# A change to a kernel

A Trainium2 kernel in raw Bass. Each change is traced through the code before it is run; then its result is given, and at the end why.

## The inputs

From the reference program:

~~~python
kernel_name = 'mk_xattn_ffn_d2_seqx_r8_2553f0'
~~~

The reference program's inputs, by name, type and shape:

~~~text
x: float32 [16, 64, 256]
ctx_512: float32 [16, 64, 64]
L0_ffn_router_w: float32 [8, 256]
L0_ffn_gate_w: float32 [8, 512, 256]
L0_ffn_up_w: float32 [8, 512, 256]
L0_ffn_down_w: float32 [8, 256, 512]
L1_xattn_Wq: float32 [2048, 256]
L1_xattn_w_kc_q: float32 [16, 128, 192]
L1_xattn_w_kc_kv: float32 [16, 128, 64]
L1_xattn_W_qr: float32 [16, 192, 64]
L1_xattn_W_kr: float32 [16, 64, 64]
L1_xattn_Wo: float32 [256, 2048]
L1_ffn_weight: float32 [256, 256]
L1_ffn_scale: float32 [256]
L1_ffn_expert_masks: float32 [32, 256, 256]
L1_ffn_router_w: float32 [32, 256]
~~~

## The kernel

This version passes the check below. Parts that the changes do not touch are left out, as marked.

~~~python
from contextlib import ExitStack
import numpy as np
import concourse.bass as bass
from concourse import mybir
F32, F32R, BF16, I32, U32 = mybir.dt.float32, mybir.dt.float32r, mybir.dt.bfloat16, mybir.dt.int32, mybir.dt.uint32
ALU, ACT, AX = mybir.AluOpType, mybir.ActivationFunctionType, mybir.AxisListType
P = 128
NT = 8
H = 256
S = 64
NPAIR = 16
NKV = 8
# ... lines 13 to 17 left out
NE = 8
FF = 512
NBLK = 24
XROW = 258
# ... lines 22 to 33 left out
C_HEAD, C_HALF, C_IOTA, C_ROW, C_TILE, C_KCOS, C_KSIN, C_QCOS = 0, 2, 4, 132, 133, 144, 208, 272
C_W = C_QCOS + 3 * 2 * S
Q_SCALE = float(np.float32(1.0) / np.sqrt(np.float32(HD)))
class Chain:
    def __init__(self, eng, sem):
        self.eng, self.sem, self.base, self.n = eng, sem, 0, 0
# ... lines 40 to 49 left out
class Routing:
    def __init__(self, sb, s, n_e, n_blk, choices):
        n = choices * NT
        self.n_e, self.n_blk, self.choices = n_e, n_blk, choices
        self.logits = sb(f"logits{s}", [P, NT, n_e])
        self.top = sb(f"top{s}", [P, NT, 8])
        self.top_i = sb(f"top_i{s}", [P, NT, 8], U32)
        self.top_f = sb(f"top_f{s}", [P, NT, choices])
        self.hot = sb(f"hot{s}", [P, choices, NT, n_e])
# ... lines 59 to 65 left out
        self.y_index = sb(f"y_index{s}", [P, n], U32)
        self.at_row = sb(f"at_row{s}", [P, n, P], BF16)
        self.of_block = sb(f"of_block{s}", [P, 3, n, n_blk], BF16)
        self.owner = sb(f"owner{s}", [P, n_blk], U32)
def build(nc, x, ctx_in, cst_in, router_w, gate_w, up_w, down_w, wq, w_kc_q, w_kc_kv, w_qr, w_kr, wo,
          weight, scale, masks, router_d, out):
    with ExitStack() as ctx:
        places = {}
        place = [SBUF_BASE]
        def sb(name, shape, dt=F32):
            n = int(np.prod(shape[1:])) * (2 if dt == BF16 else 4)
            at = place[0]
            place[0] = (at + n + 31) // 32 * 32
            places[name] = at
            return nc.alloc_sbuf_tensor_at(name, shape, dt, offset=at)
        def over(name, base, shape, dt):
            return nc.alloc_sbuf_tensor_at(name, shape, dt, offset=places[base])
        def sem(name):
            return ctx.enter_context(nc.semaphore(name))
# ... lines 85 to 88 left out
        cst = sb("cst", [P, C_W])
# ... lines 90 to 99 left out
        before = sb("before", [P, P], BF16)
# ... lines 101 to 121 left out
        RB = Routing(sb, "_b", NE, NBLK, 2)
        gate = sb("gate", [P, 2, NT])
        below = sb("below", [P, NBLK, NE])
        block_e = sb("block_e", [P, NBLK])
        block_ei = sb("block_ei", [P, NBLK], U32)
        below2 = sb("below2", [P, NBLK, NE])
        block_w = sb("block_w", [P, 2, NBLK])
# ... lines 129 to 144 left out
        mx_rest = sb("mx_rest", [P, 2, 32])
        mx_parts = sb("mx_parts", [P, 3, 32], BF16)
        mxT = [sb(f"mxT{i}", [96, P], BF16) for i in range(2)]
        pT = [sb(f"pT{i}", [P, 512]) for i in range(4)]
        den_rec = sb("den_rec", [P, 32])
        att = sb("att", [P, H])
        place[0] = a_place
        xq32 = sb("xq32", [P, NT, H])
        xrow = sb("xrow", [P, NT, XROW], BF16)
        xg = [sb(f"xg{i}", [P, XROW], BF16) for i in range(4)]
        xgT = [sb(f"xgT{i}", [P, H], BF16) for i in range(2)]
        relu = [sb(f"relu{i}", [P, FF]) for i in range(2)]
        hid = [sb(f"hid{i}", [P, FF]) for i in range(4)]
        hid_q = [sb(f"hid_q{i}", [P, FF], BF16) for i in range(2)]
# ... lines 159 to 164 stand in the diff
        XNT = sb("XNT", [P, 2, NT * P])
        place[0] = b_place
        f_wq = [sb(f"f_wq{i}", [P, 2, H]) for i in range(2)]
        f_kcq = [sb(f"f_kcq{i}", [P, 2, QD]) for i in range(2)]
        f_wo = [sb(f"f_wo{i}", [P, 2, 2 * KD]) for i in range(2)]
        f_kv = [sb(f"f_kv{i}", [P, 2, S]) for i in range(2)]
        f_qr = [sb(f"f_qr{i}", [P, 3, S]) for i in range(2)]
        f_kr = [sb(f"f_kr{i}", [P, S]) for i in range(2)]
        woT = sb("woT", [P, 2, H])
        qrwT = sb("qrwT", [S, 2, 2, QD])
        krT = sb("krT", [S, P])
        AW = [sb(f"AW{i}", [P, 2, 2 * QD]) for i in range(2)]
        MW = [sb(f"MW{i}", [P, 2, 2 * P]) for i in range(2)]
        roped = [sb(f"roped{i}", [P, 2, 512]) for i in range(NUNIT)]
# ... lines 179 to 194 left out
        RD = Routing(sb, "_d", NE_D, NT, 1)
# ... lines 196 to 202 left out
        packed = sb("packed", [P, 2, NPAIR_D // PACK])
        pair_ei = sb("pair_ei", [P, NPAIR_D // PACK], U32)
        pair_bi = sb("pair_bi", [P, NPAIR_D // PACK], U32)
        dg = sb("dg", [P, NT, 2 * H])
        dgT = sb("dgT", [P, NT, 2 * P])
        pT_d = [sb(f"pT_d{i}", [P, 2 * P]) for i in range(4)]
        place[0] = max(place[0], c_end)
        m_raw = [sb(f"m_raw{i}", [P, 4, 2, H]) for i in range(4)]
        w_raw = sb("w_raw", [P, 2, H])
        wT = sb("wT", [P, 2, H])
        rdT = sb("rdT", [P, 2, NE_D])
        o_scale = sb("o_scale", [P, 2])
        rd_raw = sb("rd_raw", [NE_D, H])
# ... lines 216 to 222 stand in the diff
        parts_ready, v_ready = sem("parts_ready"), sem("v_ready")
        turned, k_unturned, q_unturned = sem("turned"), sem("k_unturned"), sem("q_unturned")
        nat_ready, nat_read = sem("nat_ready"), sem("nat_read")
        mx_ready, mx_turned, mxT_ready = sem("mx_ready"), sem("mx_turned"), sem("mxT_ready")
        scores_ready, probs_ready, probs_used = sem("scores_ready"), sem("probs_ready"), sem("probs_used")
        att_read, x1_ready = sem("att_read"), sem("x1_ready")
        dve_chain, pool_chain = sem("dve_chain"), sem("pool_chain")
        raw_loaded = [sem(f"raw_loaded{i}") for i in range(2)]
        raw_used, w_summed, w_total, w_rec_ready, w_scaled = (sem(n) for n in ("raw_used", "w_summed", "w_total", "w_rec_ready", "w_scaled"))
        tern_ready, tern_turned, tern_done = sem("tern_ready"), sem("tern_turned"), sem("tern_done")
        magic_set = sem("magic_set")
        r_loaded, r_turned, r_ready = sem("r_loaded"), sem("r_turned"), sem("r_ready")
        XN_ready, XN_turned, XNT_ready, logits_ready = sem("XN_ready"), sem("XN_turned"), sem("XNT_ready"), sem("logits_ready")
# ... lines 236 to 241 stand in the diff
        h_scale_ready, relu_ready = sem("h_scale_ready"), sem("relu_ready")
        hid_done, hq_ready, h_turned, hT_ready, y_ready, y_copied = (sem(n) for n in ("hid_done", "hq_ready", "h_turned", "hT_ready", "y_ready", "y_copied"))
        y_stored = [sem(f"y_stored{i}") for i in range(2)]
        y_back, x2_ready, XNT_split = [sem(f"y_back{t}") for t in range(NT)], sem("x2_ready"), sem("XNT_split")
        kv_rotated, kv_turned, kvrT_ready = sem("kv_rotated"), sem("kv_turned"), sem("kvrT_ready")
        f_loaded = [sem(f"f_loaded{i}") for i in range(2)]
        A_split = sem("A_split")
        A_ready, A_done, wo_turned, woT_done = (sem(n) for n in ("A_ready", "A_done", "wo_turned", "woT_done"))
        qr_turned, qrwT_done, V_ready, V_done, M_ready, M_done = (sem(n) for n in ("qr_turned", "qrwT_done", "V_ready", "V_done", "M_ready", "M_done"))
        q_ready, roped_ready, keyed, qrT_ready = (sem(n) for n in ("q_ready", "roped_ready", "keyed", "qrT_ready"))
        s_ready, s_less, s_exp, prob_ready = (sem(n) for n in ("s_ready", "s_less", "s_exp", "prob_ready"))
        prob_turned, probT_ready, c_ready, ctxT_ready = (sem(n) for n in ("prob_turned", "probT_ready", "c_ready", "ctxT_ready"))
        o_ready, x3_ready, pe_waited = sem("o_ready"), sem("x3_ready"), sem("pe_waited")
# ... lines 255 to 262 left out
        def row(a, t):
            return a[:, bass.ds(t, 1), :].rearrange("p a d -> p (a d)")
        def inverse_root(dve, link):
            y, (a, b) = rstd[:], (root_tmp[:, i, :] for i in range(2))
            link(dve.tensor_scalar(half_bits[:], var[:].bitcast(I32), 1, None, ALU.arith_shift_right))
            link(dve.tensor_scalar(y.bitcast(I32), half_bits[:], -1.0, float(0x5F3759DF), ALU.mult, ALU.add))
            for _ in range(3):
                link(dve.tensor_tensor(a, y, y, ALU.mult))
                link(dve.scalar_tensor_tensor(b, a, -0.5, var[:], ALU.mult, ALU.mult))
                link(dve.scalar_tensor_tensor(y, b, 1.5, y, ALU.add, ALU.mult))
        def positions(dve, link, R, start, nth, B):
            n = R.choices * NT
            link(dve.tensor_tensor(R.base[:], R.base[:], start[:, None, :].to_broadcast([P, NT, R.n_e]), ALU.add))
            for k in range(R.choices):
                link(dve.tensor_tensor(R.picked[:], R.hot[:, k], R.base[:], ALU.mult))
                link(dve.tensor_reduce(R.pos[:, 0, k * NT:(k + 1) * NT], R.picked[:], AX.X, ALU.add))
            pos, lo, blk = (R.pos[:, i, :] for i in range(3))
            link(dve.tensor_copy(R.pos_i[:], pos))
            link(dve.tensor_scalar(R.pos_i[:], R.pos_i[:], 7, None, ALU.arith_shift_right))
            link(dve.tensor_copy(blk, R.pos_i[:]))
            link(dve.scalar_tensor_tensor(lo, blk, -float(P), pos, ALU.mult, ALU.add))
            link(dve.tensor_copy(R.y_index[:], pos))
            link(dve.tensor_tensor(R.of_block[:, 0], blk[:, :, None].to_broadcast([P, n, R.n_blk]),
                                   cst[:, None, C_IOTA:C_IOTA + R.n_blk].to_broadcast([P, n, R.n_blk]), ALU.is_equal))
            for k in range(R.choices):
                c = slice(k * NT, (k + 1) * NT)
# ... lines 289 to 298 stand in the diff
            for back in range(NT):
                pe.matmul(B[:, back * R.n_e:n], (ones_b if back else before)[:], hot[:, 0:n - back * R.n_e],
                          start=back == 0, stop=back == NT - 1, skip_group_check=True)
            for t in range(NT):
                mm = pe.matmul(B[:, n:n + R.n_e], ones_b[:], hot[:, t * R.n_e:(t + 1) * R.n_e],
                               start=t == 0, stop=t == NT - 1, skip_group_check=True)
            mm.then_inc(counted, 1)
        def sort(pe, R, B, nth):
            pe.wait_ge(spots_ready, nth)
            n = R.choices * NT
# ... lines 309 to 315 stand in the diff
                ins = dve.max(R.top[:, t, :], R.logits[:, t, :])
            link(ins)
            for t in range(NT):
                ins = dve.max_index(R.top_i[:, t, :], R.top[:, t, :], R.logits[:, t, :])
            link(ins)
        def mark(dve, link, R):
            link(dve.tensor_copy(R.top_f[:], R.top_i[:, :, 0:R.choices]))
            for k in range(R.choices):
                link(dve.tensor_tensor(R.hot[:, k], R.top_f[:, :, k:k + 1].to_broadcast([P, NT, R.n_e]),
                                       cst[:, None, C_IOTA:C_IOTA + R.n_e].to_broadcast([P, NT, R.n_e]), ALU.is_equal))
        @block.sync
        def _(sp):
            sp.dma_start(X[:], x.rearrange("(t p) d -> p t d", p=P)).then_inc(x_loaded, 16)
            sp.dma_start(ctxn[:], ctx_in.rearrange("(t p) d -> p t d", p=P)).then_inc(ctx_loaded, 16)
            for g in range(2):
                sp.dma_start(ctx2[64 * g:64 * g + 64], ctx_in.rearrange("(b s) d -> s b d", s=S)).then_inc(ctx_loaded, 16)
            sp.dma_start(cst[:], cst_in).then_inc(ctx_loaded, 16)
            sp.dma_start(r_raw[:], router_w).then_inc(r_loaded, 16)
            with sp.Fori(0, NE // 2) as i:
                for par in range(2):
                    sp.wait_ge(raw_used, 2 * i + par + 1)
                    for m, w in enumerate((gate_w, up_w, down_w)):
                        sp.dma_start(raw[par][:, m, :].rearrange("p (c h) -> p c h", h=w.shape[2]),
                                     w[bass.ds(2 * i + par, 1)].rearrange("a (c p) h -> p (a c) h", p=P)).then_inc(raw_loaded[par], 16)
            def load_fold(u, par):
                for dst, src in ((f_wq, wq.rearrange("(h k) i -> k h i", k=KD)[:, bass.ds(2 * u, 2), :]),
                                 (f_kcq, w_kc_q.rearrange("h k q -> k h q")[:, bass.ds(2 * u, 2), :]),
                                 (f_wo, wo.rearrange("(c o) n -> o c n", o=P)[:, :, bass.ds(2 * KD * u, 2 * KD)]),
                                 (f_kv, w_kc_kv.rearrange("h k d -> k h d")[:, bass.ds(2 * u, 2), :]),
                                 (f_qr, w_qr.rearrange("(u c p) r -> u p c r", c=3, p=P)[bass.ds(u, 1)].rearrange("a p c r -> p (a c) r")),
                                 (f_kr, w_kr[bass.ds(P * u, P), :])):
                    sp.dma_start(dst[par][:], src).then_inc(f_loaded[par], 16)
            sp.wait_ge(tern_ready, 3 * NE)
            for par in range(2):
                load_fold(par, par)
# ... lines 351 to 361 stand in the diff
            with sp.Fori(1, NU // 2) as i:
                for par in range(2):
                    sp.wait_ge(V_ready, 2 * i + par + 1)
                    load_fold(2 * i + par, par)
            def load_masks(g):
                sp.dma_start(m_raw[g % 4][:], masks[4 * g:4 * g + 4].rearrange("e (c p) i -> p e c i", p=P)).then_inc(m_loaded[g % 4], 16)
            for g in range(4):
                load_masks(g)
            for g in range(4, 8):
                sp.wait_ge(m_turned, 4 * (g - 3) + 4)
                load_masks(g)
            rows = n_rows.rearrange("(t p) d -> p t d", p=P)
            sp.wait_ge(x3_ready, NT)
            sp.dma_start(rows[:, :, H:], X[:]).then_inc(n_stored, 16)
            sp.wait_ge(XW_ready, NT)
            sp.dma_start(rows[:, :, 0:H], XN[:]).then_inc(n_stored, 16)
        @block.gpsimd
        def _(pool):
# ... lines 380 to 385 left out
            for g in range(2):
                pool.tensor_tensor(v_all[:, :, :, g, 0:HD], ctx2[:].rearrange("p b (k d) -> p b k d", d=HD),
                                   cst[:, 2 + g:3 + g, None, None].to_broadcast([P, 2 * NT, NKV, HD]), ALU.mult).then_inc(v_all_ready, 1)
                pool.tensor_copy(v_all[:, :, :, g, HD], cst[:, 2 + g:3 + g, None].to_broadcast([P, 2 * NT, NKV])).then_inc(v_all_ready, 1)
# ... lines 390 to 403 left out
            pool.affine_select(out=before_e[:], in_=before_e[:], compare_op=ALU.is_ge, fill=1.0, base=0,
                               pattern=[[-1, NE_D]], channel_multiplier=1).then_inc(bconsts_built, 1)
            link(pool.memset(mask_m[:], 1.0))
            link(pool.memset(mask_m[0:64, P:P + 64], 0.0))
            link(pool.memset(mask_m[64:P, 64:P], 0.0))
            for dst, src in ((kvr2[:], ctx2[:]), (kvr[:, :, 0, :], ctxn[:])):
                n = src.shape[1]
                r = rot[:, 0:n, :]
                cos = cst[:, None, C_KCOS:C_KCOS + S].to_broadcast([P, n, S])
                sin = cst[:, None, C_KSIN:C_KSIN + S].to_broadcast([P, n, S])
                link(pool.tensor_tensor(dst, src, cos, ALU.mult))
                link(pool.tensor_tensor(r[:, :, 0:32], src[:, :, 32:64], sin[:, :, 0:32], ALU.mult))
                link(pool.tensor_tensor(r[:, :, 32:64], src[:, :, 0:32], sin[:, :, 32:64], ALU.mult))
                link(pool.tensor_tensor(dst, dst, r, ALU.add))
# ... lines 418 to 436 stand in the diff
                pool.indirect_dma_start(out=dg[:, b, :], out_offset=None, in_=n_rows,
                                        in_offset=bass.IndirectOffsetOnAxis(ap=RD.owner[:, b:b + 1], axis=0)).then_inc(d_gathered[b], 16)
            pool.wait_ge(z_added, NPAIR_D + 4)
            for b in range(NT):
                pool.indirect_dma_start(out=out, out_offset=bass.IndirectOffsetOnAxis(ap=RD.owner[:, b:b + 1], axis=0),
                                        in_=dg[:, b, H:], in_offset=None).then_inc(out_stored, 16)
            pool.wait_ge(out_stored, 16 * NT)
        @block.tensor
        def _(pe):
            pe.sem_inc(turned, 6)
            pe.sem_inc(scores_ready, 8)
            pe.sem_inc(probs_used, 8)
            pe.sem_inc(tern_turned, 6)
            pe.sem_inc(w_total, 2)
# ... lines 451 to 486 left out
            def turn_weights(e, par, m, after_queries=True):
# ... lines 488 to 492 left out
                B = bank[1 - m % 2].bitcast(BF16)
                for c in range(4 if m < 2 else 2):
                    for k in range(2 if m < 2 else 4):
                        src = tern[par][:, m, (c * 2 + k if m < 2 else c * 4 + k) * P:][:, 0:P]
                        o = k * FF + c * P if m < 2 else k * H + c * P
                        mm = pe.transpose(B[:, o:o + P], src, ident[:])
                mm.then_inc(tern_turned, 1)
            def attend(t, par, units):
                pe.wait_ge(mxT_ready, t + 1)
                for q in units:
                    if q == 0:
                        total(t, par)
                    if q < 4:
                        B = bank[4 + q % 2]
                        pe.wait_ge(probs_ready, 4 * t + q + 1)
                        for j in range(4):
                            for b in range(2):
                                r = 4 * q + j
                                o = B[:, (2 * j + b) * 64:(2 * j + b) * 64 + 64]
# ... lines 512 to 548 left out
            with pe.Fori(0, NT // 2 - 1) as i:
# ... lines 550 to 579 left out
            count(pe, RB, bank[4])
            sort(pe, RB, bank[5], 1)
            pe.wait_ge(block_e_ready, 1)
            pe.wait_ge(owner_ready, 1)
            pe.sem_inc(h_turned, 2)
            def turn_rows(j, q, r):
                pe.wait_ge(gathered[r], 16 * q + 16)
                pe.wait_ge(xgT_ready, j + 1)
                for k in range(2):
                    mm = pe.transpose(bank[0].bitcast(BF16)[:, k * P:(k + 1) * P], xg[r][:, k * P:(k + 1) * P], ident[:])
                mm.then_inc(xg_turned, 1)
            def expert_of(j):
                return pe.value_load(block_ei[0:1, bass.ds(j, 1)], min_val=0, max_val=NE - 1)
            def gate_up(j, par, e):
                pe.wait_ge(xgT_ready, j + 2)
                pe.wait_ge(hid_done, j + 1)
                for k in range(2):
                    for m in range(2):
                        mm = pe.matmul(bank[1 + 2 * m + par][:], xgT[par][:, k * P:(k + 1) * P],
                                       WGU[:, bass.ds(e, 1), k, m, :].rearrange("p a i -> p (a i)"), start=k == 0, stop=k == 1)
# ... lines 600 to 606 left out
            def down(j, par, e):
                pe.wait_ge(hT_ready, j + 2)
                pe.wait_ge(y_copied, j + 1)
                for k in range(4):
                    mm = pe.matmul(bank[6][:, 0:H], hidT[par][:, k * P:(k + 1) * P],
                                   WD[:, bass.ds(e, 1), k, :].rearrange("p a o -> p (a o)"), start=k == 0, stop=k == 3)
# ... lines 613 to 617 left out
            with pe.Fori(0, NBLK // 4 - 1) as i:
# ... lines 619 to 625 left out
            for j in range(NBLK - 4, NBLK):
                e_down = expert_of(j)
                turn_hidden(j, j % 2)
                if j + 3 < NBLK:
                    gate_up(j + 3, (j + 1) % 2, expert_of(j + 3))
                down(j, j % 2, e_down)
            pe.sem_inc(V_ready, 2)
            pe.sem_inc(keyed, 2)
            pe.sem_inc(s_ready, 1)
            pe.sem_inc(c_ready, 1)
            pe.wait_ge(kv_rotated, 1)
            pe.wait_ge(y_copied, NBLK + 1)
# ... lines 638 to 670 left out
            def rotated(u, par):
# ... lines 672 to 683 left out
                def to_keys_outer(g):
                    pe.wait_ge(roped_ready, NUNIT * u + 2 + g + 3)
                    for r in range(2):
                        for h, n, at in ((0, g, 0), (1, 2 + g, 192)):
                            pe.matmul(bank[2 + g][h * S:(h + 1) * S, :], MW[par][:, r, at:at + S], roped[n][:, r, :],
                                      start=r == 0, stop=False, skip_group_check=True)
                def to_keys_middle(g):
                    pe.wait_ge(roped_ready, NUNIT * u + 4 + g + 3)
                    for r in range(2):
                        mm = pe.matmul(bank[2 + g][:], MW[par][:, r, 64:192], roped[4 + g][:, r, :],
                                       start=False, stop=r == 1, skip_group_check=True)
# ... lines 695 to 705 left out
            def scores(u, last=False):
                pe.wait_ge(qrT_ready, 2 * u + 4)
                pe.wait_ge(A_done, 2 * u + (2 if last else 4))
                pe.sem_inc(pe_waited, 1)
# ... lines 710 to 723 left out
            def contexts(u):
                pe.wait_ge(probT_ready, 2 * u + 2)
                pe.sem_inc(pe_waited, 1)
# ... lines 727 to 746 left out
            with pe.Fori(0, NU // 2 - 1) as i:
# ... lines 748 to 768 left out
            pe.sem_inc(m_turned, 4)
            pe.wait_ge(rdT_ready, 1)
            def turn_masks(e, slot, rounds):
                pe.wait_ge(m_loaded[slot // 4], 16 * rounds)
                pe.wait_ge(WE_ready, e + 1)
                for c in range(2):
                    for k in range(2):
                        mm = pe.transpose(bank[4 + slot % 4][:, k * H + c * P:k * H + (c + 1) * P],
                                          m_raw[slot // 4][:, slot % 4, c, k * P:(k + 1) * P], identf[:])
# ... lines 778 to 829 left out
            pe.sem_inc(z_ready, 4)
            def experts_of(g):
                return pe.value_load(pair_ei[0:1, bass.ds(g, 1)], min_val=0, max_val=(1 << E_BITS * PACK) - 1)
            with pe.Fori(0, NPAIR_D // 8) as i:
                packs = [experts_of(8 // PACK * i + g) for g in range(8 // PACK)]
                for r in range(8):
# ... lines 836 to 839 left out
                    for k in range(2):
                        mm = pe.matmul(bank[4 + r % 4][:, 0:H], pT_d[r % 4][:, k * P:(k + 1) * P],
                                       WE[:, bass.ds(e, 1), k, :].rearrange("p a o -> p (a o)"), start=k == 0, stop=k == 1)
                    mm.then_inc(z_ready, 1)
        @block.scalar
        def _(act):
            act.sem_inc(probs_ready, 2)
            act.sem_inc(q_unturned, 2)
# ... lines 848 to 886 left out
            with act.Fori(0, NT // 2 - 1) as i:
# ... lines 888 to 901 left out
            act.sem_inc(xgT_ready, 1)
            act.sem_inc(hT_ready, 1)
            act.sem_inc(y_copied, 1)
            def rows(j, par, r):
                act.wait_ge(xg_turned, j + 1)
                act.activation(hs[r][:, 0:1], xg[r][:, H:H + 2].bitcast(F32), ACT.Copy, scale=block_w[:, 0, bass.ds(j, 1)])
                act.activation(xgT[par][:], bank[0].bitcast(BF16)[:, 0:H], ACT.Copy).then_inc(xgT_ready, 1)
            def relus(j, par):
                act.wait_ge(gu_ready, j + 1)
                act.wait_ge(hid_done, j + 1)
                act.activation(relu[par][:], bank[1 + par][:], ACT.Relu).then_inc(relu_ready, 1)
            def hidden_scaled(j, r):
                act.wait_ge(h_scale_ready, j + 1)
                act.activation(hid[r][:], hid[r][:], ACT.Identity, scale=hs[r][:, 4:5], bias=magic[:]).then_inc(hid_scaled, 1)
            def hidden_rows(j, par):
                act.wait_ge(h_turned, j + 3)
# ... lines 918 to 924 stand in the diff
                rows(j, j % 2, j)
                if j:
# ... lines 927 to 933 stand in the diff
                    hidden_rows(j, r % 2)
                    rows(j + 4, r % 2, r)
                    relus(j + 3, (r + 1) % 2)
                    outputs(j, 2 * i + r // 2, r % 2, r)
            for j in range(NBLK - 4, NBLK):
                if j + 1 < NBLK:
                    hidden_scaled(j + 1, (j + 1) % 4)
                hidden_rows(j, j % 2)
                if j + 3 < NBLK:
                    relus(j + 3, (j + 1) % 2)
                outputs(j, j // 2, j % 2, j % 4)
            act.wait_ge(kv_turned, 1)
            for h in range(2):
                act.activation(kvrT[:, h * 512:(h + 1) * 512], bank[4 + h][:], ACT.Copy).then_inc(kvrT_ready, 1)
            act.sem_inc(qrT_ready, 2)
            act.sem_inc(ctxT_ready, 2)
            def fold(u, par):
# ... lines 951 to 956 left out
                act.activation(VW[:, bass.ds(u, 1), :].rearrange("p a o -> p (a o)"), bank[2][:, 0:H], ACT.Copy).then_inc(V_done, 1)
# ... lines 958 to 971 left out
            def contexts(u):
                act.wait_ge(c_ready, u + 2)
                for g in range(2):
                    act.activation(ctxT[:, bass.ds(u, 1), g * 512:(g + 1) * 512].rearrange("p a n -> p (a n)"), bank[6 + g][:],
# ... lines 976 to 984 left out
            with act.Fori(0, NU // 2 - 1) as i:
# ... lines 986 to 1013 left out
            def blocks_of(g):
                return act.value_load(pair_bi[0:1, bass.ds(g, 1)], min_val=0, max_val=(1 << B_BITS * PACK) - 1)
            with act.Fori(0, NPAIR_D // 8) as i:
                packs = [blocks_of(8 // PACK * i + g) for g in range(8 // PACK)]
                for r in range(8):
                    b = (packs[r // PACK] >> (B_BITS * (r % PACK))) & (NT - 1)
                    act.wait_ge(z_ready, 8 * i + r + 1)
                    act.activation(pT_d[r % 4][:], dgT[:, bass.ds(b, 1), :].rearrange("p a n -> p (a n)"), ACT.Copy).then_inc(pT_ready, 1)
        @block.vector
        def _(dve):
            link = Chain(dve, dve_chain)
            dve.sem_inc(nat_read, 2)
            dve.sem_inc(att_read, 1)
# ... lines 1027 to 1031 left out
            def aggregate():
# ... lines 1033 to 1035 left out
                link(dve.tensor_scalar(var[:], mv[:, :, 1], EPS, None, ALU.add))
                inverse_root(dve, link)
            dve.sem_inc(raw_used, 2)
            dve.sem_inc(w_rec_ready, 1)
            dve.sem_inc(tern_done, 6)
# ... lines 1041 to 1046 left out
            link(dve.tensor_tensor(k_rest[:], ctxn[:], k_split[:, :, 0, :], ALU.subtract))
            link(dve.tensor_copy(k_split[:, :, 1, :], k_rest[:]))
            link(dve.tensor_tensor(k_split[:, :, 2, :], k_rest[:], k_split[:, :, 1, :], ALU.subtract))
            for term, part in enumerate((0, 1, 2, 0, 1, 0)):
                for g in range(2):
                    ins = dve.tensor_copy(k_all[:, :, :, term, g, :],
                                          k_split[:, :, part, :].rearrange("p t (k d) -> p t k d", d=HD))
            link(ins)
            def parts(t, par):
# ... lines 1056 to 1058 left out
                link(dve.tensor_scalar(qn[:], row(X, t), row(mv, t)[:, 0:1], rstd[:, bass.ds(t, 1)], ALU.subtract, ALU.mult))
                dve.wait_ge(turned, 3 * t + 3)
                link(dve.tensor_copy(Q[:, :, 0, :], qv))
                link(dve.tensor_tensor(qr, qv, Q[:, :, 0, :], ALU.subtract))
# ... lines 1063 to 1066 left out
                dve.tensor_copy(k_parts[par][:].rearrange("p k a g d -> p (k a g d)"),
                                k_all[:, bass.ds(t, 1)].rearrange("p t k a g d -> p (t k a g d)"))
                dve.tensor_tensor(Q[:, :, 5, :], qr, Q[:, :, 3, :], ALU.subtract).then_inc(parts_ready, 1)
            def values(t, par):
                dve.tensor_copy(v_blk[par][:].rearrange("p b k g e -> p (b k g e)"),
                                v_all[:, bass.ds(2 * t, 2)].rearrange("p b k g e -> p (b k g e)")).then_inc(v_ready, 1)
            def unturn(t, par):
# ... lines 1074 to 1076 left out
                for g in range(2):
                    ins = dve.tensor_scalar(kT[par][:, :, :, g, :], T, cst[0:KROWS, g:g + 1], None, ALU.mult)
                ins.then_inc(k_unturned, 1)
            def maxima(t):
# ... lines 1081 to 1086 left out
                link(dve.tensor_tensor(mx_rest[:, 0, :], mx[:], mx_parts[:, 0, :], ALU.subtract))
                link(dve.tensor_copy(mx_parts[:, 1, :], mx_rest[:, 0, :]))
                dve.tensor_tensor(mx_parts[:, 2, :], mx_rest[:, 0, :], mx_parts[:, 1, :], ALU.subtract).then_inc(mx_ready, 1)
# ... lines 1090 to 1092 left out
            def add_att(t):
# ... lines 1094 to 1096 left out
                dve.tensor_tensor(att[:].rearrange("p (h d) -> p h d", d=HD), o[:, :, 0:HD],
                                  den_rec[:, :, None].to_broadcast([P, 32, HD]), ALU.mult).then_inc(att_read, 1)
                dve.wait_ge(att_read, t + 2)
                dve.tensor_tensor(row(X, t), row(X, t), att[:], ALU.add).then_inc(x1_ready, 1)
            def mean(e, par):
                dve.wait_ge(w_total, e + 3)
                link(dve.tensor_scalar(w_sum2[:], bank[6][:, 64:67], 1.0 / (FF * H), EPS, ALU.mult, ALU.max))
                dve.tensor_copy(w_mean[:, bass.ds(e, 1), :].rearrange("p a m -> p (a m)"), w_sum2[:])
                dve.reciprocal(w_rec[par][:], w_sum2[:]).then_inc(w_rec_ready, 1)
            def ternary(e, par):
                for m in range(3):
                    dve.wait_ge(w_scaled, 3 * e + m + 1)
                    dve.wait_ge(tern_turned, 3 * e + m + 1)
                    dve.tensor_scalar(tern[par][:, m, :], raw[par][:, m, :], MAGIC, 1.0, ALU.subtract, ALU.min).then_inc(tern_ready, 1)
                dve.wait_ge(tern_ready, 3 * e + 3)
                dve.sem_inc(raw_used, 1)
            def unturn_weights(e, m):
                dve.wait_ge(tern_turned, 3 * e + m + 7)
                src = bank[1 - m % 2].bitcast(BF16)[:]
                if m < 2:
                    dst = WGU[:, bass.ds(e, 1), :, m, :].rearrange("p a k i -> p (a k) i")
                    src = src.rearrange("p (k i) -> p k i", k=2)
                else:
                    dst = WD[:, bass.ds(e, 1)].rearrange("p a k o -> p (a k o)")
# ... lines 1121 to 1147 left out
            with dve.Fori(0, NT // 2 - 2) as i:
# ... lines 1149 to 1165 left out
            def normalise():
                aggregate()
                for t in range(NT):
                    ins = dve.tensor_scalar(XN[:, t, :], X[:, t, :], mv[:, t, 0:1], rstd[:, t:t + 1], ALU.subtract, ALU.mult)
# ... lines 1170 to 1181 left out
            dve.tensor_scalar(xrow[:, :, 0:H], xq32[:], MAGIC, None, ALU.subtract).then_inc(xrow_ready, 1)
            dve.wait_ge(logits_ready, 1)
            link(dve.tensor_copy(RB.logits[:].rearrange("p t e -> p (t e)"), bank[3][:, 64:64 + NT * NE]))
            best(dve, link, RB)
            dve.tensor_tensor(gate[:, 0, :], RB.top[:, :, 1], RB.top[:, :, 0], ALU.subtract).then_inc(gap_ready, 1)
            mark(dve, link, RB)
            dve.tensor_tensor(RB.hot_b[:], RB.hot[:, 0], RB.hot[:, 1], ALU.add).then_inc(hot_ready, 1)
            dve.wait_ge(gate_exp, 1)
            link(dve.tensor_scalar(gate[:, 0, :], gate[:, 1, :], 1.0, None, ALU.add))
# ... lines 1191 to 1193 left out
            link(dve.tensor_copy(RB.base[:].rearrange("p t e -> p (t e)"), bank[4][:, 0:NT * NE]))
            link(dve.tensor_scalar(RB.counts_i[:, 0, :], bank[4][:, NT * NE:NT * NE + NE], float(P - 1), None, ALU.add))
            link(dve.tensor_scalar(RB.counts_i[:, 0, :], RB.counts_i[:, 0, :], 7, None, ALU.arith_shift_right))
            n_blocks, upto, start = (RB.counts[:, i, :] for i in range(3))
            link(dve.tensor_copy(n_blocks, RB.counts_i[:, 0, :]))
            link(dve.tensor_tensor_scan(upto, ones[:, 0:NE], n_blocks, 0.0, ALU.mult, ALU.add))
            link(dve.tensor_tensor(start, upto, n_blocks, ALU.subtract))
            link(dve.tensor_scalar(start, start, float(P), None, ALU.mult))
            positions(dve, link, RB, start, 1, bank[5])
            link(dve.tensor_tensor(below[:], upto[:, None, :].to_broadcast([P, NBLK, NE]),
                                   cst[:, C_IOTA:C_IOTA + NBLK, None].to_broadcast([P, NBLK, NE]), ALU.is_le))
            link(dve.tensor_reduce(block_e[:], below[:], AX.X, ALU.add))
            link(dve.tensor_scalar(block_e[:], block_e[:], float(NE - 1), None, ALU.min))
# ... lines 1207 to 1210 left out
            link(dve.tensor_tensor(below[:], block_e[:, :, None].to_broadcast([P, NBLK, NE]),
                                   cst[:, None, C_IOTA:C_IOTA + NE].to_broadcast([P, NBLK, NE]), ALU.is_equal))
            for k in range(2):
                link(dve.tensor_tensor(below2[:], below[:], w_prod[:, k:k + 1, :].to_broadcast([P, NBLK, NE]), ALU.mult))
                link(dve.tensor_reduce(block_w[:, k, :], below2[:], AX.X, ALU.add))
            dve.sem_inc(block_w_ready, 1)
            dve.sem_inc(hid_done, 2)
            def hidden(j, r):
# ... lines 1219 to 1228 left out
                dve.tensor_scalar(h[:, 5:6], h[:, 2:3], block_w[:, 1, bass.ds(j, 1)], None, ALU.mult)
                dve.tensor_scalar(h[:, 4:5], h[:, 3:4], h[:, 0:1], QMAX, ALU.mult, ALU.mult).then_inc(h_scale_ready, 1)
            def integers(j, par, r):
                dve.wait_ge(hid_scaled, j + 1)
                dve.wait_ge(h_turned, j + 1)
                dve.tensor_scalar(hid_q[par][:], hid[r][:], MAGIC, None, ALU.subtract).then_inc(hq_ready, 1)
# ... lines 1235 to 1238 left out
            with dve.Fori(1, NBLK // 4) as i:
# ... lines 1240 to 1243 left out
                link.leave(NBLK // 4 - 1, 16)
            integers(NBLK - 1, (NBLK - 1) % 2, (NBLK - 1) % 4)
            dve.sem_inc(roped_ready, 2)
            dve.sem_inc(s_less, 4)
            def split(hi, lo, src):
                link(dve.tensor_copy(hi[:], src[:]))
                return dve.tensor_tensor(lo[:], src[:], hi[:].bitcast(F32), ALU.subtract)
            def fold(u, par):
# ... lines 1252 to 1260 left out
                dve.tensor_tensor(MW[par][:], bank[3][:].rearrange("p (r n) -> p r n", r=2),
                                  mask_m[:, None, :].to_broadcast([P, 2, 2 * P]), ALU.mult).then_inc(M_done, 1)
            def rope(u, n):
# ... lines 1264 to 1267 left out
                for r in range(2):
                    at = C_QCOS + (2 * c + r) * S
                    ins = dve.tensor_tensor(roped[n][:, r, :].rearrange("p (b s) -> p b s", s=S), src,
                                            cst[:, None, at:at + S].to_broadcast([P, 8, S]), ALU.mult)
                ins.then_inc(roped_ready, 1)
            def less_max(u, h):
                dve.wait_ge(s_ready, u + 2)
                dve.wait_ge(prob_turned, 2 * u + 0) if not isinstance(u, int) or u else None
                src = bank[4 + h][:].rearrange("p (t l) -> p t l", l=S)
                link(dve.tensor_reduce(s_stat[:, h, 0, :], src, AX.X, ALU.max))
                dve.tensor_tensor(prob[:, :, h, :], src, s_stat[:, h, 0, :, None].to_broadcast([P, NT, S]), ALU.subtract).then_inc(s_less, 1)
            def by_sum(u, h):
                dve.wait_ge(s_exp, 2 * u + h + 1)
                link(dve.tensor_reduce(s_stat[:, h, 1, :], prob[:, :, h, :], AX.X, ALU.add))
                link(dve.reciprocal(s_stat[:, h, 2, :], s_stat[:, h, 1, :]))
# ... lines 1283 to 1289 stand in the diff
                dve.wait_ge(x2_ready, t + 1)
                link(dve.bn_stats(stats[:, t, :], X[:, t, :]))
            normalise()
            for h in range(NT // 2):
                dve.wait_ge(XNT_ready, NT // 2 + h + 1)
                dve.tensor_tensor(XNT_lo[:, :, 2 * h * P:2 * (h + 1) * P], bank[h][:].rearrange("p (k n) -> p k n", k=2),
                                  XNT_hi[:, :, 2 * h * P:2 * (h + 1) * P].bitcast(F32), ALU.subtract).then_inc(XNT_split, 1)
            for n in range(NUNIT):
                rope(0, n)
            fold(1, 1)
            def pair(u):
                for h in range(2):
                    less_max(u - 1, h)
                for h in range(2):
# ... lines 1304 to 1306 left out
            with dve.Fori(0, NU // 2 - 1) as i:
# ... lines 1308 to 1318 left out
            link(dve.tensor_scalar(w_raw[:], w_raw[:], 2.0, MAGIC, ALU.mult, ALU.add))
            link(dve.tensor_scalar(w_raw[:], w_raw[:], MAGIC, 1.0, ALU.subtract, ALU.min))
            link(dve.tensor_scalar(w_raw[:], w_raw[:], -1.0, None, ALU.max))
            dve.tensor_tensor(w_raw[:], w_raw[:], o_scale[:, :, None].to_broadcast([P, 2, H]), ALU.mult).then_inc(w_scaled_d, 1)
            dve.wait_ge(w_turned_d, 1)
            link(dve.tensor_copy(wT[:].rearrange("p k o -> p (k o)"), bank[4][:]))
            dve.sem_inc(WE_ready, 4)
            def mask(e, r):
                dve.wait_ge(m_turned, e + 5)
                dve.tensor_tensor(WE[:, bass.ds(e, 1)].rearrange("p a k o -> p (a k o)"), bank[4 + r][:],
                                  wT[:].rearrange("p k o -> p (k o)"), ALU.mult).then_inc(WE_ready, 1)
            for h in range(NT // 2):
# ... lines 1331 to 1333 left out
                for t in range(2):
                    dve.tensor_tensor(X[:, 2 * h + t, :], X[:, 2 * h + t, :], bank[h][:, t * H:(t + 1) * H], ALU.add).then_inc(x3_ready, 1)
# ... lines 1336 to 1345 left out
            dve.tensor_tensor(l_exp[:], RD.logits[:], RD.top[:, :, 0:1].to_broadcast([P, NT, NE_D]), ALU.subtract).then_inc(less_ready, 1)
# ... lines 1347 to 1349 left out
            link(dve.tensor_reduce(top_w[:, 0, :], l_exp[:], AX.X, ALU.add))
# ... lines 1351 to 1358 left out
            link(dve.tensor_tensor_scan(end, ones[:, 0:NE_D], n_tok, 0.0, ALU.mult, ALU.add))
            link(dve.tensor_tensor(start, end, n_tok, ALU.subtract))
# ... lines 1361 to 1363 left out
            link(dve.tensor_tensor(col(2), col(1), col(0), ALU.add))
            link(dve.tensor_copy(ecol_i[:, 0:1], col(1)))
            link(dve.tensor_scalar(ecol_i[:, 1:2], col(2), -1.0, None, ALU.add))
# ... lines 1367 to 1369 left out
            link(dve.tensor_tensor(col(6), col(4), col(3), ALU.subtract))
            link(dve.scalar_tensor_tensor(col(6), col(6), 1.0, col(5), ALU.add, ALU.mult))
            dve.sem_inc(ecol_ready, 1)
            for v, src in enumerate((None, col(1), col(2), cst[0:NE_D, C_ROW:C_ROW + 1])):
# ... lines 1374 to 1377 left out
            link(dve.tensor_tensor(col(8), col(7), col(6), ALU.add))
            link(dve.tensor_tensor(col(9), col(3), col(7), ALU.subtract))
            dve.tensor_scalar(pair_v[:, 0, :], ones[0:NE_D, :], col(9), None, ALU.mult)
            iota = cst[:, C_IOTA:C_IOTA + NPAIR_D]
            link(dve.tensor_scalar(pair_hot[:, 0, :], iota[0:NE_D], col(7), None, ALU.is_ge))
            dve.scalar_tensor_tensor(pair_hot[:, 1, :], iota[0:NE_D], col(8), pair_hot[:, 0, :], ALU.is_lt, ALU.mult).then_inc(ecol_ready, 1)
# ... lines 1384 to 1386 left out
            link(dve.tensor_tensor(blk, blk, iota, ALU.add))
            link(dve.tensor_scalar(row_p, blk, float(P), cst[:, C_ROW:C_ROW + 1], ALU.mult, ALU.add))
            link(dve.tensor_tensor(mask_lo, row_p, lo, ALU.is_ge))
            link(dve.tensor_tensor(mask_d, row_p, hi, ALU.is_lt))
            link(dve.tensor_tensor(mask_d, mask_d, mask_lo, ALU.mult))
            link(dve.tensor_scalar(block, blk, 0.0, float(NT - 1), ALU.max, ALU.min))
            for half, (value, bits, out) in enumerate(((expert, E_BITS, pair_ei), (block, B_BITS, pair_bi))):
                of = value.rearrange("p (g r) -> p g r", r=PACK)
                total = of[:, :, 0]
                for r in range(1, PACK):
                    into = packed[:, half, :] if r < PACK - 1 else out[:]
                    link(dve.scalar_tensor_tensor(into, of[:, :, r], float(1 << bits * r), total, ALU.mult, ALU.add))
                    total = into
            dve.sem_inc(pairs_ready, 1)
            for e in range(3 * NE_D // 4, NE_D):
                mask(e, e % 4)
            dve.sem_inc(z_added, 4)
            for b in range(NT):
                dve.wait_ge(d_gathered[b], 16)
            def blocks_of(g):
                return dve.value_load(pair_bi[0:1, bass.ds(g, 1)], min_val=0, max_val=(1 << B_BITS * PACK) - 1)
            with dve.Fori(0, NPAIR_D // 8) as i:
                packs = [blocks_of(8 // PACK * i + g) for g in range(8 // PACK)]
                for r in range(8):
                    b = (packs[r // PACK] >> (B_BITS * (r % PACK))) & (NT - 1)
                    j = 8 * i + r
                    at = dg[:, bass.ds(b, 1), H:].rearrange("p a o -> p (a o)")
                    dve.wait_ge(z_ready, j + 5)
                    dve.wait_ge(z_added, j + 4)
                    dve.scalar_tensor_tensor(at, bank[4 + r % 4][:, 0:H], mask_d[:, bass.ds(j, 1)], at, ALU.mult, ALU.add).then_inc(z_added, 1)
def constants():
# ... lines 1418 to 1422 left out
    c[:, C_IOTA:C_IOTA + P] = np.arange(P)
    c[:, C_ROW] = p
    c[:, C_TILE:C_TILE + NT] = P * np.arange(NT)
    pos = np.arange(S, dtype=np.float32)
    def angles(dim):
        inv = np.float32(1.0) / np.float32(10000.0) ** (np.arange(0, dim, 2, dtype=np.float32) / np.float32(dim))
        a = np.repeat(pos[:, None] * inv[None, :], 2, axis=-1).astype(np.float32)
        return np.cos(a), np.sin(a)
    cos, sin = angles(S)
    sin = np.concatenate([-sin[:, :S // 2], sin[:, S // 2:]], axis=1)
# ... lines 1433 to 1435 left out
    sin = np.concatenate([sin[:, QD // 2:], -sin[:, :QD // 2]], axis=1)
# ... lines 1437 to 1449 left out
def kernel(**inputs):
# ... lines 1451 to 1456 left out
    for name, shape in LAYOUTS.items():
        a = np.ascontiguousarray(np.asarray(inputs[name]).reshape(shape))
        arrays[f"in_{name}_dram"] = a
        args.append(nc.dram_tensor(f"in_{name}_dram", a.shape, mybir.dt.from_np(a.dtype), kind="ExternalInput").ap())
    args.append(nc.dram_tensor("out_0_dram", (NT * P, H), F32, kind="ExternalOutput").ap())
# ... lines 1462 to 1464 left out
~~~

## The check

Each version is built for the chip and then run in the instruction-level simulator with its race detector on. The run must end, and the outputs must be finite and agree with the reference within bounds. A version can fail by a data race, a semaphore race, a deadlock, NaN or inf, wrong values, a read of memory that it has not written, or a refusal by the build. The simulator fills memory that was never written with NaN and refuses most reads of bytes that still belong to an earlier tile.

## Change 1, to the kernel above

~~~diff
--- before.py
+++ after.py
@@ -159,6 +159,9 @@
         hidT = [sb(f"hidT{i}", [P, FF], BF16) for i in range(2)]
         y = [sb(f"y{i}", [P, H]) for i in range(2)]
         yg = sb("yg", [P, NT, 2, H])
+        RB.slot_part = sb("slot_part", [P, 2 * NT, NBLK], BF16)
+        RB.owner_f = sb("owner_f", [P, NBLK])
+        RB.slot = sb("slot", [P, NBLK], U32)
         assert place[0] <= SBUF_END - 2 * 4 * NT * H
         place[0] = SBUF_END - 2 * 4 * NT * H
         XN = sb("XN", [P, NT, H])
@@ -216,7 +219,7 @@
         assert place[0] <= SBUF_END - 2 * 4 * NT * H
         n_rows = nc.dram_tensor("n_rows", (NT * P, 2 * H), F32).ap()
         x_rows = nc.dram_tensor("x_rows", (NT * P, XROW // 2), U32).ap()
-        y_rows = nc.dram_tensor("y_rows", (NBLK * P, H), F32).ap()
+        y_rows = nc.dram_tensor("y_rows", (2 * NT * P + P, H), F32).ap()
         x_loaded, ctx_loaded, out_stored = sem("x_loaded"), sem("ctx_loaded"), sem("out_stored")
         consts_built = sem("consts_built")
         bconsts_built, negsel_built, v_all_ready = sem("bconsts_built"), sem("negsel_built"), sem("v_all_ready")
@@ -236,6 +239,7 @@
         xs_ready, xq_ready, xrow_ready, xrow_stored = sem("xs_ready"), sem("xq_ready"), sem("xrow_ready"), sem("xrow_stored")
         gap_ready, gate_exp, hot_ready, counted = sem("gap_ready"), sem("gate_exp"), sem("hot_ready"), sem("counted")
         spots_ready, owner_summed, owner_ready = sem("spots_ready"), sem("owner_summed"), sem("owner_ready")
+        slot_ready = sem("slot_ready")
         block_e_ready = sem("block_e_ready")
         gathered = [sem(f"gathered{i}") for i in range(4)]
         xg_turned, xgT_ready, block_w_ready, gu_ready, hid_scaled = (sem(n) for n in ("xg_turned", "xgT_ready", "block_w_ready", "gu_ready", "hid_scaled"))
@@ -289,10 +293,18 @@
                 dve.tensor_tensor(R.of_block[:, 1, c], R.of_block[:, 0, c],
                                   cst[:, C_TILE:C_TILE + NT, None].to_broadcast([P, NT, R.n_blk]), ALU.mult)
             dve.tensor_scalar(R.of_block[:, 2], R.of_block[:, 0], cst[:, C_ROW:C_ROW + 1], None, ALU.mult)
+            if R.choices == 2:
+                for k in range(2):
+                    c = slice(k * NT, (k + 1) * NT)
+                    dve.tensor_scalar(R.slot_part[:, c], R.of_block[:, 0, c], float((k - 2) * NT * P), None, ALU.mult)
             dve.tensor_tensor(R.at_row[:], lo[:, :, None].to_broadcast([P, n, P]),
                               cst[:, None, C_IOTA:C_IOTA + P].to_broadcast([P, n, P]), ALU.is_equal).then_inc(spots_ready, 1)
             dve.wait_ge(owner_summed, nth)
             dve.tensor_copy(R.owner[:], B[:, 0:R.n_blk]).then_inc(owner_ready, 1)
+            if R.choices == 2:
+                link(dve.tensor_copy(R.owner_f[:], B[:, 0:R.n_blk]))
+                dve.scalar_tensor_tensor(R.slot[:], B[:, R.n_blk:2 * R.n_blk], float(2 * NT * P), R.owner_f[:],
+                                         ALU.add, ALU.add).then_inc(slot_ready, 1)
         def count(pe, R, B):
             hot = R.hot_b[:].rearrange("p t e -> p (t e)")
             n = NT * R.n_e
@@ -309,7 +321,10 @@
             for c in range(n):
                 for part in (1, 2):
                     mm = pe.matmul(B[:, 0:R.n_blk], R.at_row[:, c, :], R.of_block[:, part, c, :],
-                                   start=c == 0 and part == 1, stop=c == n - 1 and part == 2)
+                                   start=c == 0 and part == 1, stop=c == n - 1 and part == 2, skip_group_check=True)
+                if R.choices == 2:
+                    mm = pe.matmul(B[:, R.n_blk:2 * R.n_blk], R.at_row[:, c, :], R.slot_part[:, c, :],
+                                   start=False, stop=c == n - 1, skip_group_check=True)
             mm.then_inc(owner_summed, 1)
         def best(dve, link, R):
             for t in range(NT):
@@ -351,11 +366,9 @@
             sp.wait_ge(xrow_ready, 1)
             sp.dma_start(x_rows.rearrange("(t p) d -> p t d", p=P), xrow[:].bitcast(U32)).then_inc(xrow_stored, 16)
             for par in range(2):
-                sp.sem_inc(y_stored[par], 16)
-            with sp.Fori(0, NBLK // 2) as i:
-                for par in range(2):
-                    sp.wait_ge(y_copied, 2 * i + par + 2)
-                    sp.dma_start(y_rows[bass.ds((2 * i + par) * P, P), :], y[par][:]).then_inc(y_stored[par], 16)
+                sp.wait_ge(y_stored[par], 16 * (NBLK // 2))
+            for t in range(NT):
+                sp.dma_start(yg[:, t], y_rows[0:2 * NT * P].rearrange("(k t p) d -> p t k d", k=2, p=P)[:, t]).then_inc(y_back[t], 16)
             sp.wait_ge(x2_ready, NT)
             for c, (dst, src) in enumerate(((w_raw, weight.rearrange("(c p) i -> p c i", p=P)), (o_scale, scale), (rd_raw, router_d))):
                 sp.dma_start(dst[:], src).then_inc(d_loaded, 16)
@@ -418,19 +431,20 @@
             pool.tensor_copy(kvr[:, :, 1, :], kvr[:, :, 0, :]).then_inc(kv_rotated, 1)
             pool.wait_ge(xrow_stored, 16)
             pool.wait_ge(owner_ready, 1)
-            for j in range(NBLK):
-                if j >= 4:
+            for j in range(NBLK + 8):
+                if 4 <= j < NBLK:
                     pool.wait_ge(xgT_ready, j - 2)
                     pool.wait_ge(gathered[j % 4], 16 * (j // 4))
-                pool.indirect_dma_start(out=xg[j % 4][:].bitcast(U32), out_offset=None, in_=x_rows,
-                                        in_offset=bass.IndirectOffsetOnAxis(ap=RB.owner[:, j:j + 1], axis=0)).then_inc(gathered[j % 4], 16)
-            for par in range(2):
-                pool.wait_ge(y_stored[par], 16 * (NBLK // 2) + 16)
-            for t in range(NT):
-                for k in range(2):
-                    c = k * NT + t
-                    pool.indirect_dma_start(out=yg[:, t, k, :], out_offset=None, in_=y_rows,
-                                            in_offset=bass.IndirectOffsetOnAxis(ap=RB.y_index[:, c:c + 1], axis=0)).then_inc(y_back[t], 16)
+                if j < NBLK:
+                    pool.indirect_dma_start(out=xg[j % 4][:].bitcast(U32), out_offset=None, in_=x_rows,
+                                            in_offset=bass.IndirectOffsetOnAxis(ap=RB.owner[:, j:j + 1], axis=0)).then_inc(gathered[j % 4], 16)
+                if j == 8:
+                    pool.wait_ge(slot_ready, 1)
+                if j >= 8:
+                    b = j - 8
+                    pool.wait_ge(y_copied, b + 2)
+                    pool.indirect_dma_start(out=y_rows, out_offset=bass.IndirectOffsetOnAxis(ap=RB.slot[:, b:b + 1], axis=0),
+                                            in_=y[b % 2][:], in_offset=None).then_inc(y_stored[b % 2], 16)
             pool.wait_ge(n_stored, 32)
             pool.wait_ge(owner_ready, 2)
             for b in range(NT):
@@ -918,7 +932,8 @@
                 act.activation(hidT[par][:], bank[5].bitcast(BF16)[:, 0:FF], ACT.Copy).then_inc(hT_ready, 1)
             def outputs(j, h, par, r):
                 act.wait_ge(y_ready, j + 1)
-                act.wait_ge(y_stored[par], 16 * h + 16)
+                if h:
+                    act.wait_ge(y_stored[par], 16 * h)
                 act.activation(y[par][:], bank[6][:, 0:H], ACT.Copy, scale=hs[r][:, 5:6]).then_inc(y_copied, 1)
             act.wait_ge(block_w_ready, 1)
             for j in range(4):
@@ -927,7 +942,7 @@
                     relus(j - 1, (j - 1) % 2)
                 if j == 2:
                     hidden_scaled(0, 0)
-            with act.Fori(0, NBLK // 4 - 1) as i:
+            for i in range(NBLK // 4 - 1):
                 for r in range(4):
                     j = 4 * i + r
                     hidden_scaled(j + 1, (r + 1) % 4)
@@ -1283,7 +1298,7 @@
                 dve.tensor_tensor(prob[:, :, h, :], prob[:, :, h, :], s_stat[:, h, 2, :, None].to_broadcast([P, NT, S]), ALU.mult).then_inc(prob_ready, 1)
             fold(0, 0)
             for t in range(NT):
-                dve.wait_ge(y_back[t], 32)
+                dve.wait_ge(y_back[t], 16)
                 link(dve.scalar_tensor_tensor(X[:, t, :], yg[:, t, 0, :], gate[:, 0, t:t + 1], X[:, t, :], ALU.mult, ALU.add))
                 dve.scalar_tensor_tensor(X[:, t, :], yg[:, t, 1, :], gate[:, 1, t:t + 1], X[:, t, :],
                                          ALU.mult, ALU.add).then_inc(x2_ready, 1)
~~~

### Trace

1. Hunks in order.
 - SBUF: `slot_part` [P,16,24] BF16 (768 B), `owner_f` (96 B) and `slot` U32 (96 B) after `yg`.
 - DRAM: `y_rows` goes from 3072 to 2176 rows.
 - New semaphore `slot_ready`.
 - `positions`: DVE writes `slot_part` before `spots_ready`; after `owner_ready` it reads bank 5 twice more and writes `owner_f` and `slot`.
 - `sort`: extra matmuls into columns 24:48 of bank 5.
 - SP: the y stores and the initial `y_stored` increments go; a wait for 192 and eight plain loads of `yg` arrive.
 - Pool: the row gathers are interleaved with 24 scatters into `y_rows`; the `yg` gathers go.
 - ACT: `outputs` waits 16*h only if h is nonzero; its `Fori` becomes a Python loop.
 - DVE: `y_back[t]` threshold goes from 32 to 16.

2. Slot values. `float((k - 2) * NT * P)` gives -2048 for k=0 and -1024 for k=1, both exact in BF16. For a filled row exactly one (token, choice) matches, so column 24+blk sums to one of these. `owner_f` is the token, t*128+p. Slot = part + 2048 + owner: token for k=0, 1024+token for k=1. An empty row has sum 0 and owner 0, so its slot is 2048. The maximum is 2048, below 2176. All 2048 token-choice rows are therefore written once, provided each lands in one of the 24 blocks: 2048 assignments over 8 experts need at most 16+7=23 blocks. It fits.

3. Does `start=False` on the slot columns pick up stale data? The first matmul in bank 5 is c=0, part 1, with `start=True`. The Trainium skill's PSUM page states that this clears the bits of the whole 2 KiB bank in the quadrants written, so the first slot matmul overwrites columns 24:48 and the other 15 add. The output covers 128 partitions in both groups, and the columns are disjoint. No second start follows in that sort. The last `mm` with the increment is the slot matmul of c=15, and PE completes matmuls in order. The accumulation holds.

4. Ordering of `slot_part`. It reads `of_block[:, 0]`, written by a linked op, and is written before the at_row op that increments `spots_ready`; VectorE is strict FIFO, and PE waits `spots_ready`. For RD, `choices` is 1 and neither branch runs, so the attributes placed on RB alone are enough.

5. DVE now reads bank 5 after raising `owner_ready`. Can PE overwrite it? `turn_rows` uses bank 0, `gate_up` banks 1 to 4, `down` bank 6. Bank 5 is next written by the hidden transposes (ACT reads it in `hidden_rows`), whose source `hid_q` is produced by `integers` on DVE with `hq_ready`, later in DVE order than the slot op. The wait inside `turn_hidden` is among left-out lines, but the transposes need that data anyway. The operands are legal: one PSUM input, one SBUF input, U32 output in SBUF; `owner_f` is linked before it is read.

6. Pool order and deadlock. Gathers 0 to 7 are issued as before. At j=8: gather 8 waits `xgT_ready` 6; ACT starts at 1 and `rows(4)` makes it 6. Then `slot_ready`, then scatter 0 waits `y_copied` 2, made by `outputs(0)`. In ACT, `rows(4)` precedes `outputs(0)`, which precedes `rows(5)`. Gather 9 waits 7, i.e. `rows(5)`, which needs gather 5, long issued.
 In the middle, j=16: gather 16 needs `rows(12)`, scatter 8 needs `outputs(8)`, which follows `rows(12)`. `outputs(8)` has h=4, par=0 and waits `y_stored[0]` 64: scatters 0,2,4,6, issued before gather 15. In the tail, j=31 issues scatter 23 on `y_copied` 25, from `outputs(23)`, which waits `y_stored[1]` 176, i.e. 11 scatters 1..21. No cycle.

7. Semaphore counts. With the SP increments of 16 gone, `y_stored[par]` counts only scatters. Scatter b cannot be issued until `outputs(b)`, which needs scatter b-2 complete, so two DMAs never share one of these semaphores in flight. SP waits 16*12=192 on each, the full total. `if h` needs a Python int; the loop is now unrolled, so h is an int in both callers. Both parities at h=0 skip the wait, and `y` is then unused.

8. Read-back. `y_rows[0:2048]` viewed "(k t p) d -> p t k d" and indexed at t is [128, 2, 256], matching `yg[:, t]`. Row k*1024 + t*128 + p is the slot for choice k, token t*128+p, as step 2 gives. One DMA makes 16 on `y_back[t]`, matching the new wait. SP's waits cover all scatters with full counts, so the bytes have landed. SP does not hold up the producers: the fold loads for u=0,1 and the `x_rows` store come earlier in its queue.

9. Do scatters collide in DRAM? Empty rows all name row 2048. Inside one DMA the duplicates leave one writer's data, which the Trainium skill's DMA page describes; row 2048 is never read. Across DMAs, scatters b and b+1 may be in flight together. With about 20 blocks used, the trailing empty blocks all write row 2048, and nothing orders 22 against 23. Strictly that is a write-write overlap with no reader. The passing kernel's unordered scatters into `out` show only that a scatter does not count as a write of the whole tensor; whether the detector compares data-dependent rows cannot be settled here. This stays open as the main risk.

10. Space and aliases. The growth is 960 bytes before an assert whose total cannot be formed from printed lines. `slot_part`, `owner_f` and `slot` are first written by DVE in `positions`, after all attention is in X, and are fully written before use. The base addresses `b_place` and `c_end` are left out. `y_index` is now computed without a reader, which is harmless.

11. Weighing. Values, counts, PSUM flags and queue order all close. The riskiest new access is the shared spare row 2048 in overlapping scatters: no line orders it, but its content never reaches `yg`, since SP loads rows 0 to 2047 only, after the full 192. A race report there is possible; a pass is the likelier forecast.

Verdict before the run: it passes the check (chance of passing: 69 in 100).

### Result

The version failed with a data race.

~~~text
RaceCondition: Single-core race (core 0)
WRITE(y_rows) without proper synchronization with prior op WRITE(y_rows) that updates y_stored0 to 160, but this WRITE only waited on y_stored0 >= 144. Both are SDMA packets (numbered per (queue, engine) ring, over the whole run, in the order their producers registered them): prior is packet #42 on SWDGE queue 0 (qPoolDynamic) engine 15; current is packets on SWDGE queue 0 (qPoolDynamic) engines 0,1,2,3,4,5,6,7,8,9,10,11,12,13,14,15 (#43 on engine 0): one is a single packet on engine 15 and the other is sprayed over several engines, of which that one is not known to move, alone, the bytes both [cut]
Prior Instruction I-670 :  PL DMACopy out=[dt.float32@y_rows_set:[[256, 2176], [1, 256]]] in=[dt.float32@y0_160_set:[[256, 128], [1, 256]], dt.uint32@slot_165_set+18:[[24, 128], [1, 1]], R[Pool_last_index_668]] queue=qPoolDynamic mode=Copy oob_is_err=True cce_op=AluOpType.bypass single_packet=False ant_dge_precooked=False  update:S[y_stored0]+=16
Current Instruction I-674 :  PL DMACopy out=[dt.float32@y_rows_set:[[256, 2176], [1, 256]]] in=[dt.float32@y1_161_set:[[256, 128], [1, 256]], dt.uint32@slot_165_set+19:[[24, 128], [1, 1]], R[Pool_last_index_672]] queue=qPoolDynamic mode=Copy oob_is_err=True cce_op=AluOpType.bypass single_packet=False ant_dge_precooked=False  update:S[y_stored1]+=16
~~~

## Trying a fix

Step 9 found this fault: the scatters of `slot` columns 18 and 19 share spare row 2048. The prior raises `y_stored0` to 160; the current one had only waited for 144. The repair tried here supplies the wait for the preceding scatter, on Pool, where all scatters are issued.

~~~diff
--- before.py
+++ after.py
@@ -444,4 +444,6 @@
                     b = j - 8
                     pool.wait_ge(y_copied, b + 2)
+                    if b:
+                        pool.wait_ge(y_stored[(b - 1) % 2], 16 * ((b + 1) // 2))
                     pool.indirect_dma_start(out=y_rows, out_offset=bass.IndirectOffsetOnAxis(ap=RB.slot[:, b:b + 1], axis=0),
                                             in_=y[b % 2][:], in_offset=None).then_inc(y_stored[b % 2], 16)
~~~

Scatter 19 now waits for `y_stored0` 160, the full count of scatter 18, and by induction every pair is ordered. The awaited DMA is already issued, so no cycle arises, and the next increment of that semaphore comes after the wait. Duplicate indices inside one scatter remain, and write only the unread row 2048. A refusal of those, or a fault in reused space among left-out lines, is the remaining risk; a pass is likely. Chance of passing: 86 in 100.

The patched version passed the check.

The pass confirms that the missing order between neighbouring scatters was the fault; it does not prove which row they shared, and the patched version was not run on a chip. The wait cures the race but adds more order than needed: it gives up the overlap of every adjacent pair, shared row or not, and holds later gathers behind it. Distinct empty-row targets, computed where `R.slot` is written and with `y_rows` sized for them, would keep that overlap.

## Why change 1 failed

Two scatters that may name one row need a wait between them; nothing orders their writes across DMA engines. Before the change each block stored to its own rows, `bass.ds((2 * i + par) * P, P)`.

On a chip (not run) the outputs should still be right, since the contested row is never read, and the Trainium skill's DMA page says a repeated row within one DMA keeps one writer's data.

The trace in hindsight. Step 9 had the access: "the trailing empty blocks all write row 2048, and nothing orders 22 against 23." It then held that row comparison "cannot be settled here", and step 11 let the missing reader outweigh the overlap. A data race needs only two unordered accesses to the same bytes, at least one of them a write; it needs no reader.

The passing kernel's scatters into `out` were protected by naming distinct token rows. If the checker compares rows, they pass and row 2048 collides; if it compared whole tensors, they would already have failed.

Step 2's own bound makes the overlap certain. At most 23 blocks are used, so block 23 is always empty. With fewer than 23 used, block 22 is empty too. With exactly 23, 2944 - 2048 = 896 rows are empty, and seven experts can hold at most 7*127 = 889, so every expert's last block, block 22 included, has at least 7. "About 20 blocks used" was not needed. The counts of steps 2 and 7 hold; the reported pair comes earlier than 22 and 23.

To carry over. When scatters with computed indices can be in flight together, check that padding rows get distinct targets across DMAs, or that a wait separates the DMAs: a dump row that nobody reads is still an unordered write-write pair to the race detector.
